# A change to a kernel

A Trainium2 kernel in Tile for eight cores. Each change is traced through the code before it is run; then its result is given, and at the end why.

## The inputs

From the reference program:

~~~python
kernel_name = 'mk_conv_preact_d2_conv_nhwc32_825e79'
~~~

The reference program's inputs, by name, type and shape, before any split over the cores:

~~~text
x: bfloat16 [16, 256, 32, 32]
L0_conv_pos_embedding: bfloat16 [1, 1024, 256]
L0_conv_w_qkv: bfloat16 [256, 384]
L0_conv_w_out: bfloat16 [128, 256]
L0_conv_b_out: bfloat16 [256]
L0_conv_w_ff1: bfloat16 [256, 128]
L0_conv_b_ff1: bfloat16 [128]
L0_conv_w_ff2: bfloat16 [128, 256]
L0_conv_b_ff2: bfloat16 [256]
L0_conv_g1: bfloat16 [256]
L0_conv_beta1: bfloat16 [256]
L0_conv_g2: bfloat16 [256]
L0_conv_beta2: bfloat16 [256]
L1_conv_rel_h: bfloat16 [1, 256, 1, 32]
L1_conv_rel_w: bfloat16 [1, 256, 32, 1]
L1_conv_gate_w: bfloat16 [256, 256, 3]
L1_conv_gate_b: bfloat16 [256]
L1_conv_in_proj_w: bfloat16 [1024, 256]
L1_conv_conv_w: bfloat16 [512, 1, 4]
L1_conv_conv_b: bfloat16 [512]
L1_conv_x_proj_w: bfloat16 [144, 512]
L1_conv_dt_proj_w: bfloat16 [512, 16]
L1_conv_dt_proj_b: bfloat16 [512]
L1_conv_A_log: bfloat16 [512, 64]
L1_conv_D: bfloat16 [512]
L1_conv_out_proj_w: bfloat16 [256, 512]
~~~

## The kernel

This version passes the check below.

~~~python
import concourse.bass as bass
from concourse import mybir
from concourse.masks import make_identity
BF = mybir.dt.bfloat16
F32 = mybir.dt.float32
AL = mybir.AluOpType
AF = mybir.ActivationFunctionType
AX = mybir.AxisListType
T = 32
TB = 128
L = 1024
CHUNKS = [(0, 12), (12, 20)] + [(t, T) for t in range(32, L, T)]
PLAN = [((34, 40, 46, 52, 58), 62, (74, 76, 79, 82, 85, 88, 91, 94, 101, 103, 105, 107, 110, 113), (115, 117, 119, 121, 123)),
        ((3, 7, 11, 15, 19), 24, (36, 39, 42, 46, 50, 54, 57, 61, 68, 71, 74, 77, 81, 84), (88, 92, 96, 100, 104))]
PIECES = [(t, 128) for t in range(0, 896, 128)] + [(896, 64), (960, 64)]
def input_shard_spec():
    return {"x": (("core_a", "core_b", "hbm"), None, None, None)}
def _rep(ap, dim, n):
    v = ap.unsqueeze(dim)
    shape = list(v.shape)
    shape[dim] = n
    return v.to_broadcast(shape)
def kernel(tc, ins, outs):
    nc = tc.nc
    ts = bass.ts
    V, S, P, G, Y = nc.vector, nc.scalar, nc.tensor, nc.gpsimd, nc.sync
    def I(k):
        for p in ("", "L0_conv_", "L1_conv_"):
            if p + k in ins:
                return ins[p + k]
        raise KeyError(k)
    pers_cm = tc.sbuf_pool(name="pers", bufs=1)
    pers = pers_cm.__enter__()
    dram_cm = tc.tile_pool(name="dr", bufs=1, space=bass.MemoryType.DRAM)
    dram = dram_cm.__enter__()
    ident = pers.tile([128, 128], BF, name="ident")
    make_identity(nc, ident[:])
    Bts = [pers.tile([128, TB], F32, name=f"Bt{k}") for k in range(2)]
    Czs = [pers.tile([128, TB, 2], BF, name=f"Cz{k}") for k in range(2)]
    WoT = pers.tile([128, 4, 256], BF, name="WoT")
    diagD = pers.tile([128, 4, 128], BF, name="diagD")
    x1 = pers.tile([128, 2, 2, L], BF, name="x1")
    xT = [dram.tile([2, 128, 512], BF, name=f"xT_{k}") for k in range(L // TB)]
    W = pers.tile([128, 8, 32, 64], BF, name="W")
    for t in Czs:
        V.memset(t[:], 0.0)
    wb_cm = tc.sbuf_pool(name="wb", bufs=1, side="right")
    wb = wb_cm.__enter__()
    wp_cm = tc.sbuf_pool(name="wp", bufs=1)
    wp = wp_cm.__enter__()
    ps_cm = tc.psum_pool(name="ps", bufs=3)
    ps = ps_cm.__enter__()
    def mm():
        return ps.tile([128, 512], F32, name="mm", tag="mm")
    def mt():
        return ps.tile([128, 512], F32, name="st", tag="st")
    def tp():
        return ps.tile([128, 1024], BF, name="mmt", tag="st" if side[0] is mt else "mm")
    def run(gen, n=1):
        if gen is not None:
            for _ in range(n):
                next(gen, None)
    def drain(gen):
        for _ in gen:
            pass
    order_cm = tc.manual_schedule(engines={mybir.EngineType.Activation, mybir.EngineType.Pool})
    order_cm.__enter__()
    S.preload_act_table_set("natural_log_exp_and_others")
    x_sb = wp.tile([128, 2, 2, L], BF, name="x_sb")
    xin = I("x")
    pos_sb = wp.tile([128, 8, 256], BF, name="pos_sb")
    for b in range(2):
        for ct in range(2):
            Y.dma_start(out=x_sb[:, ct, b, :], in_=xin[b, ts(ct, 128)].rearrange("c h w -> c (h w)"))
        if b == 0:
            Y.dma_start(out=pos_sb[:], in_=I("pos_embedding")[0].rearrange("(k p) c -> p k c", p=128))
    wqkv = wp.tile([128, 2, 384], BF, name="wqkv")
    S.dma_start(out=wqkv[:], in_=I("w_qkv")[:, :].rearrange("(k p) e -> p k e", p=128))
    def col(name, n, eng):
        t = wp.tile([128, n], BF, name=name + "_b")
        eng.dma_start(out=t[:], in_=I(name)[:].rearrange("(n p) -> p n", p=128), allow_slow_non_contiguous=True)
        f = wb.tile([128, n], F32, name=name + "_f")
        G.tensor_copy(f[:], t[:])
        return f
    def load(name, shape, view):
        t = wp.tile(shape, BF, name=name + "_w")
        Y.dma_start(out=t[:], in_=view)
        return t
    g1, be1 = col("g1", 2, S), col("beta1", 2, S)
    g2, be2 = col("g2", 2, Y), col("beta2", 2, Y)
    bout, bff2 = col("b_out", 2, Y), col("b_ff2", 2, Y)
    bff1 = col("b_ff1", 1, Y)
    wout = load("w_out", [128, 256], I("w_out")[:, :])
    wff1 = load("w_ff1", [128, 2, 128], I("w_ff1")[:, :].rearrange("(k p) e -> p k e", p=128))
    wff2 = load("w_ff2", [128, 256], I("w_ff2")[:, :])
    convw_b = load("conv_w", [128, 4, 4], I("conv_w")[:, 0, :].rearrange("(k p) t -> p k t", p=128))
    inw = load("in_proj_w", [128, 8, 256], I("in_proj_w")[:, :].rearrange("(k p) c -> p k c", p=128))
    gateb, convb, dtb, Dc = col("gate_b", 2, Y), col("conv_b", 4, Y), col("dt_proj_b", 4, Y), col("D", 4, Y)
    relh = load("rel_h", [128, 2, 32], I("rel_h")[0, :, 0, :].rearrange("(k p) w -> p k w", p=128))
    relw = load("rel_w", [128, 2, 32], I("rel_w")[0, :, :, 0].rearrange("(k p) w -> p k w", p=128))
    dtw = load("dt_proj_w", [128, 4, 16], I("dt_proj_w")[:, :].rearrange("(k p) r -> p k r", p=128))
    xpw = load("x_proj_w", [128, 512], I("x_proj_w")[0:128, :])
    xpw2 = wp.tile([16, 512], BF, name="xpw2")
    Y.dma_start(out=xpw2[:], in_=I("x_proj_w")[128:144, :])
    gatew = load("gate_w", [128, 2, 768], I("gate_w")[:, :, :].rearrange("(k p) c t -> p k (c t)", p=128))
    outw = load("out_proj_w", [128, 2, 512], I("out_proj_w")[:, :].rearrange("(k p) d -> p k d", p=128))
    alog = wp.tile([128, 8, 64], BF, name="alog")
    bint_b = wp.tile([128, 8], BF, name="bint_b")
    for b in range(2):
        Y.dma_start(out=alog[:].rearrange("(q b) j n -> q b j n", b=2)[:, b],
                    in_=I("A_log")[:, :].rearrange("(j q) n -> q j n", j=8))
        Y.dma_start(out=bint_b[:].rearrange("(q b) j -> q b j", b=2)[:, b],
                    in_=I("dt_proj_b")[:].rearrange("(j q) -> q j", j=8), allow_slow_non_contiguous=True)
    eps5 = wb.tile([128, 1], F32, name="eps5")
    V.memset(eps5[:], 1e-5)
    ones_g = wb.tile([128, 128], BF, name="ones_g")
    V.memset(ones_g[:], 1.0 / 16384)
    ones_c = wp.tile([128, 128], BF, name="ones_c")
    V.memset(ones_c[:], 1.0 / 256)
    ones = wp.tile([128, 128], BF, name="ones")
    V.memset(ones[:], 1.0)
    def hw(ap):
        return ap.rearrange("p (h w) -> p h w", w=32)
    def gn_half(src, b, q, m, squarer):
        sl = ts(q, 512)
        sq = wp.tile([128, 2, 512], BF, name="gn_sq", tag="gn_sq", bufs=2)
        V.tensor_tensor(out=sq[:, 0], in0=src[:, 0, b, sl], in1=src[:, 0, b, sl], op=AL.mult)
        if squarer is S:
            S.activation(sq[:, 1], src[:, 1, b, sl], AF.Square)
        else:
            V.tensor_tensor(out=sq[:, 1], in0=src[:, 1, b, sl], in1=src[:, 1, b, sl], op=AL.mult)
        for s in range(2):
            n = 0
            for ct in range(2):
                for z in range(2):
                    rhs = src[:, ct, b, q * 512 + z * 256:q * 512 + z * 256 + 256] if s == 0 else sq[:, ct, ts(z, 256)]
                    P.matmul(m[:, ts(s, 256)], lhsT=ones_g[:], rhs=rhs, start=q == 0 and n == 0, stop=q == 1 and n == 3, skip_group_check=True)
                    n += 1
    def gn_finish(m, out):
        st = wp.tile([128, 2, 16], F32, name="gn_st", tag="gn_st", bufs=2)
        V.tensor_reduce(out=st[:], in_=m[:].rearrange("p (s h g w) -> p s g h w", s=2, g=16, w=2), axis=AX.XY, op=AL.add)
        var = wp.tile([128, 16], F32, name="gn_var", tag="gn_var", bufs=2)
        V.tensor_tensor(out=var[:], in0=st[:, 0], in1=st[:, 0], op=AL.mult)
        V.tensor_tensor(out=var[:], in0=st[:, 1], in1=var[:], op=AL.subtract)
        V.tensor_scalar(out=var[:], in0=var[:], scalar1=0.0, scalar2=None, op0=AL.max)
        S.activation(var[:], var[:], AF.Ln, bias=eps5[:])
        S.activation(var[:], var[:], AF.Exp, scale=-0.5)
        yield
        V.tensor_copy(out[:, 0].rearrange("p (g w) -> p g w", w=2), _rep(var[:], 2, 2))
        V.scalar_tensor_tensor(out=out[:, 1].rearrange("p (g w) -> p g w", w=2), in0=_rep(st[:, 0], 2, 2), scalar=-1.0,
                               in1=_rep(var[:], 2, 2), op0=AL.mult, op1=AL.mult)
        yield
    side = [mt]
    def group_norm(src, b, out, squarer):
        m = side[0]()
        for q in range(2):
            gn_half(src, b, q, m, squarer)
        yield
        yield from gn_finish(m, out)
    def layer_norm(src, b, sl, dst, squarer, multiplier):
        sq = wp.tile([128, 2, 512], BF, name="ln_sq", tag="ln_sq", bufs=2)
        if squarer is S:
            S.activation(sq[:], src[:, :, b, sl], AF.Square)
        else:
            squarer.tensor_tensor(out=sq[:], in0=src[:, :, b, sl], in1=src[:, :, b, sl], op=AL.mult)
        mean = side[0]()
        for ct in range(2):
            P.matmul(mean[:], lhsT=ones_c[:], rhs=src[:, ct, b, sl], start=ct == 0, stop=ct == 1)
        m2 = wp.tile([128, 512], F32, name="ln_m2", tag="ln_m2", bufs=2)
        S.activation(m2[:], mean[:], AF.Square)
        yield
        e2 = side[0]()
        for ct in range(2):
            P.matmul(e2[:], lhsT=ones_c[:], rhs=sq[:, ct, :], start=ct == 0, stop=ct == 1)
        V.tensor_tensor(out=m2[:], in0=e2[:], in1=m2[:], op=AL.subtract)
        V.tensor_scalar(out=m2[:], in0=m2[:], scalar1=0.0, scalar2=None, op0=AL.max)
        S.activation(m2[:], m2[:], AF.Ln, bias=eps5[:])
        rs = wp.tile([128, 512], BF, name="ln_rs", tag="ln_rs", bufs=2)
        S.activation(rs[:], m2[:], AF.Exp, scale=-0.5)
        yield
        multiplier.tensor_tensor(out=dst[:, :, b, sl], in0=src[:, :, b, sl], in1=_rep(rs[:], 1, 2), op=AL.mult)
        yield
    gn1 = [wp.tile([128, 2, 32], BF, name=f"gn1_{b}") for b in range(2)]
    gn_first = group_norm(x_sb, 0, gn1[0], V)
    next(gn_first)
    posT = wp.tile([128, 2, L], BF, name="posT")
    for ct in range(2):
        t = tp()
        for k in range(8):
            P.transpose(t[:, ts(k, 128)], pos_sb[:, k, ts(ct, 128)], ident[:])
        S.copy(posT[:, ct, :], t[:])
    def center(w, g, n, name, E):
        wg = wp.tile([128, 2, n], BF, name=name + "_g")
        for k in range(2):
            E.tensor_scalar(out=wg[:, k, :], in0=w[:, k, :], scalar1=g[:, k:k + 1], scalar2=0.0, op0=AL.mult, op1=AL.add)
        m = mm()
        for k in range(2):
            P.matmul(m[:, :n], lhsT=ones_c[:], rhs=wg[:, k, :], start=k == 0, stop=k == 1)
        wc = wp.tile([128, 2, n], BF, name=name + "_c")
        for k in range(2):
            V.tensor_tensor(out=wc[:, k, :], in0=wg[:, k, :], in1=m[:, :n], op=AL.subtract)
        return wc
    def bias_of(w, be, lo, extra, name):
        beb = wp.tile([128, 2], BF, name=name + "_bb")
        V.tensor_copy(beb[:], be[:])
        m = mm()
        for k in range(2):
            P.matmul(m[:, 0:1], lhsT=w[:, k, lo:lo + 128], rhs=beb[:, k:k + 1], start=k == 0, stop=k == 1)
        t = wp.tile([128, 1], F32, name=name)
        if extra is None:
            V.tensor_copy(t[:], m[:, 0:1])
        else:
            V.tensor_tensor(out=t[:], in0=m[:, 0:1], in1=extra[:, 0:1], op=AL.add)
        return t
    wqkv_c = center(wqkv, g1, 384, "wqkv", V)
    qscale = 32 ** -0.5
    beb1 = wp.tile([128, 2], BF, name="beb1")
    V.tensor_copy(beb1[:], be1[:])
    wpad, bpad = [], []
    for n in range(2):
        pads = []
        for src in (wqkv_c, wqkv):
            t = wp.tile([128, 2, 4, 64], BF, name=f"wpad{n}{len(pads)}")
            V.memset(t[:], 0.0)
            V.tensor_copy(t[:, :, :, 0:32], src[:, :, ts(n, 128)].rearrange("p k (h e) -> p k h e", h=4))
            pads.append(t[:].rearrange("p k h e -> p k (h e)"))
        wpad.append(pads[0])
        m = mm()
        for pr in range(2):
            for k in range(2):
                P.matmul(m[:, pr:pr + 1], lhsT=pads[1][:, k, ts(pr, 128)], rhs=beb1[:, k:k + 1], start=k == 0, stop=k == 1)
        t = wp.tile([128, 2], F32, name=f"bpad{n}")
        if n == 0:
            V.tensor_scalar(out=t[:], in0=m[:, 0:2], scalar1=qscale, scalar2=None, op0=AL.mult)
        else:
            V.tensor_copy(t[:], m[:, 0:2])
            V.memset(t[32:33, :], 1.0)
            V.memset(t[96:97, :], 1.0)
        bpad.append(t)
    tok = wp.tile([128, 2, 2, L], BF, name="tok")
    tn = wp.tile([128, 2, 2, L], BF, name="tn")
    qT = wp.tile([128, 2, 2, L], BF, name="qT")
    kT = wp.tile([128, 2, 2, L], BF, name="kT")
    vv = wp.tile([128, 2, 8, 128], BF, name="vv")
    def front(b, gn, squarer, multiplier):
        yield from gn
        for q in range(2):
            sl = ts(q, 512)
            sc, sh = (_rep(_rep(gn1[b][:, n], 1, 16), 1, 2) for n in range(2))
            v4 = lambda ap: ap.rearrange("p c (h w) -> p c h w", w=32)
            p2 = wp.tile([128, 2, 512], BF, name="p2", tag="p2", bufs=2)
            (multiplier).tensor_tensor(out=v4(p2[:]), in0=v4(posT[:, :, sl]), in1=sh, op=AL.add)
            d = tok[:, :, b, sl]
            V.tensor_tensor(out=v4(d), in0=v4(x_sb[:, :, b, sl]), in1=sc, op=AL.mult)
            V.tensor_tensor(out=d, in0=d, in1=p2[:], op=AL.add)
            yield
        lns = [layer_norm(tok, b, ts(q, 512), tn, squarer, multiplier) for q in range(2)]
        if b == 0:
            for n in range(4):
                for ln in lns:
                    next(ln, None)
        for q in range(2):
            sl = ts(q, 512)
            if b == 1:
                yield from lns[q]
            for n, dst in enumerate((qT, kT)):
                for pr in range(2):
                    m = mt()
                    for ct in range(2):
                        P.matmul(m[:], lhsT=wpad[n][:, ct, ts(pr, 128)], rhs=tn[:, ct, b, sl], start=ct == 0, stop=ct == 1)
                    sc = qscale if n == 0 else 1.0
                    if b == 0 and pr == 1:
                        V.tensor_scalar(out=dst[:, pr, b, sl], in0=m[:], scalar1=sc, scalar2=bpad[n][:, pr:pr + 1], op0=AL.mult, op1=AL.add)
                    else:
                        S.activation(dst[:, pr, b, sl], m[:], AF.Identity, bias=bpad[n][:, pr:pr + 1], scale=sc)
                yield
            m = mm()
            for k in range(4):
                for ct in range(2):
                    P.matmul(m[:, ts(k, 128)], lhsT=tn[:, ct, b, q * 512 + k * 128:q * 512 + k * 128 + 128],
                             rhs=wqkv_c[:, ct, 256:384], start=ct == 0, stop=ct == 1)
            S.copy(vv[:, b, 4 * q:4 * q + 4, :], m[:].rearrange("p (k e) -> p k e", k=4))
            yield
    fr0 = front(0, gn_first, V, V)
    run(fr0, 2 + 2 + 2)
    convw = wp.tile([128, 4, 4], F32, name="convw")
    G.tensor_copy(convw[:], convw_b[:])
    wk = wp.tile([128, 4, 4, 256], BF, name="wk")
    for d in range(4):
        for k in range(4):
            G.tensor_scalar(out=wk[:, d, k, :], in0=inw[:, d, :], scalar1=convw[:, d, k:k + 1], scalar2=0.0, op0=AL.mult, op1=AL.add)
    dpad = wp.tile([128, 4, 2, 64], BF, name="dpad")
    G.memset(dpad[:], 0.0)
    for b in range(2):
        G.tensor_copy(dpad[:, :, b, 32 * b:32 * b + 16], dtw[:])
    prel = wp.tile([128, 2, 32, 32], BF, name="prel")
    for ct in range(2):
        for k in range(4):
            G.tensor_tensor(out=prel[:, ct, ts(k, 8)], in0=_rep(relh[:, ct], 1, 8), in1=_rep(relw[:, ct, ts(k, 8)], 2, 32), op=AL.add)
    bint = wb.tile([128, 8], F32, name="bint")
    G.tensor_copy(bint[:], bint_b[:])
    wzT = wb.tile([128, 2, 512], BF, name="wzT")
    wuT = wb.tile([128, 2, 4, 512], BF, name="wuT")
    wgT = wb.tile([128, 2, 3, 256], BF, name="wgT")
    xpT = wb.tile([128, 4, 144], BF, name="xpT")
    dtL = wb.tile([128, 4, 2, 64], BF, name="dtL")
    BL = wb.tile([128, 4, 2, 128], BF, name="BL")
    CL = wb.tile([128, 4, 2, 128], BF, name="CL")
    wdT = [wb.tile([64, 512], BF, name=f"wdT{b}") for b in range(2)]
    wint = wb.tile([64, 8, 64, 2], BF, name="wint")
    hgateb = wb.tile([128, 2], F32, name="hgateb")
    aexp = wp.tile([128, 8, 64], BF, name="aexp")
    def prepare():
        S.activation(aexp[:], alog[:], AF.Exp)
        gv = gatew[:].rearrange("p k (c t) -> p k t c", t=3)
        blocks = [(wzT[:, ct, :], [inw[:, 4 + k, ts(ct, 128)] for k in range(4)]) for ct in range(2)]
        blocks += [(wgT[:, ct, k, :], [gv[:, o, k, ts(ct, 128)] for o in range(2)]) for ct in range(2) for k in range(3)]
        blocks += [(WoT[:, k, :], [outw[:, o, ts(k, 128)] for o in range(2)]) for k in range(4)]
        blocks += [(xpT[:, k, :], [xpw[:, ts(k, 128)], xpw2[:, ts(k, 128)]]) for k in range(4)]
        blocks += [(wdT[b][:, :], [dpad[:, k, b, :] for k in range(4)]) for b in range(2)]
        blocks += [(wuT[:, ct, k, :], [wk[:, d, k, ts(ct, 128)] for d in range(4)]) for ct in range(2) for k in range(4)]
        for n, (o, srcs) in enumerate(blocks):
            t = tp()
            off = 0
            for z in srcs:
                w = z.shape[0]
                P.transpose(t[:z.shape[1], off:off + w], z, ident[:w, :w])
                off += w
            S.copy(o, t[:o.shape[0], :off])
            yield
        G.tensor_scalar(out=hgateb[:], in0=gateb[:], scalar1=0.5, scalar2=0.0, op0=AL.mult, op1=AL.add)
        for t in (dtL, BL, CL):
            G.memset(t[:], 0.0)
        for b in range(2):
            G.tensor_copy(dtL[:, :, b, 32 * b:32 * b + 16], xpT[:, :, 0:16])
            G.tensor_copy(BL[:, :, b, ts(b, 64)], xpT[:, :, 16:80])
            G.tensor_copy(CL[:, :, b, ts(b, 64)], xpT[:, :, 80:144])
            G.tensor_copy(wint[:, :, :, b], wdT[b][:].rearrange("r (j q) -> r j q", j=8))
        mask = wp.tile([128, 32], BF, name="mask")
        mask_f = wp.tile([128, 32], F32, name="mask_f")
        V.tensor_reduce(out=mask_f[:], in_=ident[:].rearrange("p (g m) -> p m g", g=4), axis=AX.X, op=AL.add)
        V.tensor_scalar(out=mask[:], in0=mask_f[:], scalar1=-1.0, scalar2=None, op0=AL.mult)
        for j in range(8):
            for z in range(4):
                G.tensor_tensor(out=W[:, j, ts(z, 8)], in0=_rep(mask[:, ts(z, 8)], 2, 64), in1=_rep(aexp[:, j, :], 1, 8), op=AL.mult)
                yield
        for k in range(4):
            G.tensor_scalar(out=diagD[:, k, :], in0=ident[:], scalar1=Dc[:, k:k + 1], scalar2=0.0, op0=AL.mult, op1=AL.add)
        yield
    pv_cm = tc.psum_pool(name="pv", bufs=1)
    pv = pv_cm.__enter__()
    vb = bias_of(wqkv, be1, 256, None, "vb")
    vbb = wp.tile([128, 1], BF, name="vbb")
    V.tensor_copy(vbb[:], vb[:])
    boute = wp.tile([128, 2], F32, name="boute")
    m = mm()
    for ct in range(2):
        P.matmul(m[:, ct:ct + 1], lhsT=wout[:, ts(ct, 128)], rhs=vbb[:], start=True, stop=True)
    V.tensor_tensor(out=boute[:], in0=m[:, 0:2], in1=bout[:], op=AL.add)
    wff1_c = center(wff1, g2, 128, "wff1", G)
    fb = bias_of(wff1, be2, 0, bff1, "fb")
    oT = wp.tile([128, 2, L], BF, name="oT")
    tok2 = tok
    acc = {}
    def maxima(u):
        b, qh = divmod(u, 2)
        mx = wp.tile([128, 4, 4, 2], F32, name="mx", tag="mx", bufs=2)
        for step in range(8):
            kh, qt = divmod(step, 4)
            q0 = qh * 512 + qt * 128
            for h in (1, 0, 3, 2):
                hs = ts(h % 2, 64)
                s = mm()
                P.matmul(s[:], lhsT=qT[hs, h // 2, b, q0:q0 + 128], rhs=kT[hs, h // 2, b, ts(kh, 512)], start=True, stop=True)
                V.tensor_reduce(out=mx[:, h, qt, kh:kh + 1], in_=s[:], axis=AX.X, op=AL.max)
                if h != 2 or step != 7:
                    yield
            if step == 7:
                m1 = wp.tile([128, 16], F32, name="m1", tag="m1", bufs=2)
                V.tensor_tensor(out=m1[:].rearrange("p (h q) -> p h q", h=4), in0=mx[:, :, :, 0], in1=mx[:, :, :, 1], op=AL.max)
                mb = wp.tile([128, 16], BF, name="mb", tag="mb", bufs=2)
                V.tensor_scalar(out=mb[:], in0=m1[:], scalar1=-1.0, scalar2=None, op0=AL.mult)
                yield
                yield
                t = tp()
                P.transpose(t[:16, 0:128], mb[:], ident[:])
                mr = wp.tile([16, 128], BF, name="mr", tag="mr", bufs=2)
                S.copy(mr[:], t[:16, 0:128])
                for h in range(4):
                    r = 64 * (h % 2) + 32
                    Y.dma_start(out=qT[r:r + 1, h // 2, b, ts(qh, 512)].rearrange("p (q k) -> p q k", q=4), in_=mr[4 * h:4 * h + 4, :])
        yield
    def attend(u):
        b, qh = divmod(u, 2)
        O = pv.tile([128, 512], F32, name="O", tag="O")
        SM = pv.tile([128, 512], F32, name="SM", tag="SM")
        acc[u] = (O, SM)
        prev = None
        for kt in range(9):
            cur = []
            for h in range(4):
                if kt < 8:
                    hs = ts(h % 2, 64)
                    s = mm() if u == 3 and h == 3 else mt()
                    P.matmul(s[:], lhsT=kT[hs, h // 2, b, ts(kt, 128)], rhs=qT[hs, h // 2, b, ts(qh, 512)], start=True, stop=True)
                    pr = wp.tile([128, 512], BF, name="pr", tag="pr", bufs=10)
                    S.activation(pr[:], s[:], AF.Exp)
                    cur.append(pr)
                    if h < 3:
                        yield
            if prev is not None:
                k = kt - 1
                for h in range(4):
                    hs = slice(32 * h, 32 * h + 32)
                    P.matmul(O[hs, :], lhsT=vv[:, b, k, hs], rhs=prev[h][:], start=k == 0, stop=k == 7)
                for h in range(4):
                    hs = slice(32 * h, 32 * h + 32)
                    P.matmul(SM[hs, :], lhsT=ones[:, 0:32], rhs=prev[h][:], start=k == 0, stop=k == 7)
            prev = cur
            yield
    def post(u, E):
        b, qh = divmod(u, 2)
        sl = ts(qh, 512)
        O, SM = acc.pop(u)
        rl = wp.tile([128, 512], F32, name="rl", tag="rl", bufs=1)
        S.activation(rl[:], SM[:], AF.Ln)
        S.activation(rl[:], rl[:], AF.Exp, scale=-1.0)
        V.tensor_tensor(out=oT[:, b, sl], in0=O[:], in1=rl[:], op=AL.mult)
        yield
        for ct in range(2):
            m = mm()
            P.matmul(m[:], lhsT=wout[:, ts(ct, 128)], rhs=oT[:, b, sl], start=True, stop=False)
            P.matmul(m[:], lhsT=ident[:], rhs=tok[:, ct, b, sl], start=False, stop=True)
            S.activation(tok2[:, ct, b, sl], m[:], AF.Identity, bias=boute[:, ct:ct + 1])
        yield
        yield from layer_norm(tok2, b, sl, tn, E, E)
    def feed(b, qs, bank):
        hid = []
        for q in qs:
            m = mm()
            for ct in range(2):
                P.matmul(m[:], lhsT=wff1_c[:, ct, :], rhs=tn[:, ct, b, ts(q, 512)], start=ct == 0, stop=ct == 1)
            hid.append(m)
        yield
        for n, m in enumerate(hid):
            hd = wp.tile([128, 512], BF, name="hd", tag="hd", bufs=2)
            S.activation(hd[:], m[:], AF.Gelu, bias=fb[:])
            hid[n] = hd
        S.preload_act_table_set("natural_log_exp_and_others")
        yield
        for q, hd in zip(qs, hid):
            sl = ts(q, 512)
            for ct in range(2):
                m = bank()
                P.matmul(m[:], lhsT=wff2[:, ts(ct, 128)], rhs=hd[:], start=True, stop=False)
                P.matmul(m[:], lhsT=ident[:], rhs=tok2[:, ct, b, sl], start=False, stop=False)
                P.matmul(m[:], lhsT=ident[:], rhs=x_sb[:, ct, b, sl], start=False, stop=True)
                if bank is mt and ct:
                    S.activation(x1[:, ct, b, sl], m[:], AF.Identity, bias=bff2[:, ct:ct + 1])
                else:
                    V.tensor_scalar(out=x1[:, ct, b, sl], in0=m[:], scalar1=bff2[:, ct:ct + 1], scalar2=None, op0=AL.add)
            yield
    gn2 = [wb.tile([128, 2, 32], BF, name=f"gn2_{b}") for b in range(2)]
    xs = wb.tile([128, 2, 2, L + 6], BF, name="xs")
    G.memset(xs[:, :, :, 0:4], 0.0)
    G.memset(xs[:, :, :, L + 4:L + 6], 0.0)
    def second_input(b, E):
        for lo, hi in ((0, 5), (5, 32)):
            n = hi - lo
            rows = lambda ap: ap.rearrange("p c (h w) -> p c h w", w=32)
            sc, sh = (_rep(_rep(gn2[b][:, k], 1, n), 1, 2) for k in range(2))
            d = rows(xs[:, :, b, 4 + 32 * lo:4 + 32 * hi])
            F = V if lo == 0 else E
            F.tensor_tensor(out=d, in0=rows(x1[:, :, b, 32 * lo:32 * hi]), in1=sc, op=AL.mult)
            F.tensor_tensor(out=d, in0=d, in1=sh, op=AL.add)
            F.tensor_tensor(out=d, in0=d, in1=prel[:, :, lo:hi, :], op=AL.add)
            yield
    def residual0():
        yield from feed(0, (0, 1), mm)
        yield from group_norm(x1, 0, gn2[0], S)
        yield from second_input(0, V)
    def residual1():
        yield from feed(1, (0,), mm)
        gn_half(x1, 1, 0, gnm, S)
        yield
    AHEAD = 10
    fr1 = front(1, group_norm(x_sb, 1, gn1[1], S), S, G)
    prep = prepare()
    posts = res0 = None
    mg = mg_prev = ag = ag_prev = None
    for g in range(32 + AHEAD):
        if g == 8:
            order_cm.__exit__(None, None, None)
            order_cm = tc.manual_schedule(engines={mybir.EngineType.Activation, mybir.EngineType.Pool, mybir.EngineType.PE})
            order_cm.__enter__()
        if g == 4:
            drain(fr0)
        if g == AHEAD:
            side[0] = mm
        if g == 16:
            drain(fr1)
        if g == 32:
            mg, mg_prev = None, mg
        if g < 32 and g % 8 == 0:
            mg, mg_prev = maxima(g // 8), mg
        if g >= AHEAD and (g - AHEAD) % 8 == 0:
            u = (g - AHEAD) // 8
            ag_prev = ag
            ag = attend(u)
        for h in range(4):
            run(ag)
            run(mg)
            if h > 1:
                run(mg_prev)
            if h == 1 and ag_prev is not None:
                drain(ag_prev)
                ag_prev = None
                if posts is not None:
                    drain(posts)
                posts = post(u - 1, G)
            if h == 2:
                run(prep, 3 if g < AHEAD else 2)
            if h % 2:
                run(fr0)
        if g > 1:
            run(fr1, 2 - g % 2)
        run(posts)
        if g == AHEAD + 16 + 6:
            drain(posts)
            posts = None
            res0 = residual0()
        if g == 37:
            drain(res0)
            drain(posts)
            posts = None
            gnm = mm()
            res0 = residual1()
        run(res0)
    drain(ag)
    drain(prep)
    drain(res0)
    drain(post(3, V))
    drain(feed(1, (1,), mt))
    gn_half(x1, 1, 1, gnm, S)
    pv_cm.__exit__(None, None, None)
    p0_cm = tc.psum_pool(name="p0", bufs=2)
    p0 = p0_cm.__enter__()
    u0 = wb.tile([128, 4, 2, TB], BF, name="u0")
    banks = [p0.tile([128, 2, 2, TB], F32, name="u0m", tag="u0m") for _ in range(2)]
    def project_image(b):
        for d in range(4):
            n = 0
            for c in range(4):
                for ct in range(2):
                    P.matmul(banks[d // 2][:, d % 2, b, :], lhsT=wuT[:, ct, c, ts(d, 128)], rhs=xs[:, ct, b, 1 + c:1 + c + TB], start=n == 0, stop=n == 7)
                    n += 1
    project_image(0)
    drain(gn_finish(gnm, gn2[1]))
    S.preload_act_table_set("silu_and_others")
    drain(second_input(1, G))
    project_image(1)
    for d in range(4):
        S.activation(u0[:, d], banks[d // 2][:, d % 2], AF.Silu, bias=convb[:, d:d + 1])
    p0_cm.__exit__(None, None, None)
    ps_cm.__exit__(None, None, None)
    wp_cm.__exit__(None, None, None)
    pw_cm = tc.sbuf_pool(name="pw", bufs=1)
    pw = pw_cm.__enter__()
    fins = {n: pw.tile([128, 2, 2, n], BF, name=f"fin{n}") for n in sorted({n for _, n in PIECES})}
    sp_cm = tc.sbuf_pool(name="sp", bufs=2)
    sp = sp_cm.__enter__()
    pa_cm = tc.psum_pool(name="pa", bufs=2)
    pa = pa_cm.__enter__()
    def bank():
        return pa.tile([128, 512], F32, name="pre", tag="pre")
    blk = {}
    def project(k):
        t0 = k * TB
        r = blk.setdefault(k, {})
        u = r["u"] = sp.tile([128, 4, 2, TB], BF, name="u", tag="u")
        for dp in range(2):
            m = bank()
            for dd in range(2):
                d = 2 * dp + dd
                n = 0
                for c in range(4):
                    for ct in range(2):
                        o = 4 + t0 - 3 + c
                        P.matmul(m[:, ts(dd, 256)], lhsT=wuT[:, ct, c, ts(d, 128)], rhs=xs[:, ct, :, o:o + TB], start=n == 0, stop=n == 7)
                        n += 1
                yield
                S.activation(u[:, d].rearrange("p b t -> p (b t)"), m[:, ts(dd, 256)], AF.Identity, bias=convb[:, d:d + 1])
        yield
    def project_gates(k):
        t0 = k * TB
        r = blk.setdefault(k, {})
        sz = r["sz"] = sp.tile([128, 4, 2, TB], BF, name="sz", tag="sz")
        for dp in range(2):
            m = bank()
            for dd in range(2):
                d = 2 * dp + dd
                for ct in range(2):
                    P.matmul(m[:, ts(dd, 256)], lhsT=wzT[:, ct, ts(d, 128)], rhs=xs[:, ct, :, 4 + t0:4 + t0 + TB], start=ct == 0, stop=ct == 1)
            yield
            S.copy(sz[:, 2 * dp:2 * dp + 2].rearrange("p d b t -> p (d b t)"), m[:])
        cx = r["cx"] = sp.tile([128, 2, 2, TB], BF, name="cx", tag="cx")
        m = bank()
        for o in range(2):
            n = 0
            for c in range(3):
                for ct in range(2):
                    st = 4 + t0 - 1 + c
                    P.matmul(m[:, ts(o, 256)], lhsT=wgT[:, ct, c, ts(o, 128)], rhs=xs[:, ct, :, st:st + TB], start=n == 0, stop=n == 5)
                    n += 1
            yield
            S.activation(cx[:, o].rearrange("p b t -> p (b t)"), m[:, ts(o, 256)], AF.Identity, bias=hgateb[:, o:o + 1], scale=0.5)
        yield
    def activate(k):
        if k * TB < L:
            u = blk[k]["u"]
            S.activation(u[:], u[:], AF.Silu)
        if k > 0:
            sz, cx = blk[k - 1]["sz"], blk[k - 1]["cx"]
            S.activation(sz[:], sz[:], AF.Silu)
            S.activation(cx[:], cx[:], AF.Tanh)
    def finish_gate(k):
        cx = blk[k]["cx"]
        G.tensor_scalar(out=cx[:], in0=cx[:], scalar1=0.5, scalar2=0.5, op0=AL.mult, op1=AL.add)
    def project_rest(k):
        r = blk[k]
        u = r["u"]
        m = bank()
        for kind, Lw, mp in ((2, dtL, 64), (0, BL, 128), (1, CL, 128)):
            n = 0
            for b in range(2):
                for d in range(4):
                    P.matmul(m[:mp, ts(kind, TB)], lhsT=Lw[:, d, b, :], rhs=u[:, d, b, :], start=n == 0, stop=n == 7)
                    n += 1
        yield
        dtT = sp.tile([64, TB], BF, name="dtT", tag="dtT")
        S.copy(dtT[:], m[:64, ts(2, TB)])
        S.copy(Bts[k % 2][:], m[:, 0:TB])
        for b in range(2):
            S.copy(Czs[k % 2][ts(b, 64), :, b], m[ts(b, 64), ts(1, TB)])
        yield
        di_f = sp.tile([128, 8, TB], F32, name="di_f", tag="di_f", bufs=1)
        for jj in range(2):
            m = bank()
            for j4 in range(4):
                P.matmul(m[:, ts(j4, TB)], lhsT=wint[:, 4 * jj + j4].rearrange("r q b -> r (q b)"), rhs=dtT[:], start=True, stop=True)
            yield
            for j4 in range(4):
                j = 4 * jj + j4
                S.activation(di_f[:, j, :], m[:, ts(j4, TB)], AF.Identity, bias=bint[:, j:j + 1])
        xx = sp.tile([128, 4, 2, TB], BF, name="xx", tag="xx", bufs=1)
        for dp in range(2):
            m = bank()
            for dd in range(2):
                for b in range(2):
                    P.matmul(m[:, ts(2 * dd + b, TB)], lhsT=wdT[b][:, ts(2 * dp + dd, 128)], rhs=dtT[:], start=True, stop=True)
            yield
            for dd in range(2):
                d = 2 * dp + dd
                S.activation(xx[:, d].rearrange("p b t -> p (b t)"), m[:, ts(dd, 256)], AF.Identity, bias=dtb[:, d:d + 1])
        yield
        dint = r["dint"] = sp.tile([128, 8, TB], BF, name="dint", tag="dint")
        S.activation(dint[:], di_f[:], AF.Softplus)
        S.activation(xx[:], xx[:], AF.Softplus)
        yield
        for d in range(4):
            (V if k == 0 else G).tensor_tensor(out=xx[:, d], in0=xx[:, d], in1=u[:, d], op=AL.mult)
            yield
        t = pa.tile([128, 2, 512], BF, name="pret", tag="pre")
        for b in range(2):
            for d in range(4):
                P.transpose(t[:, b, ts(d, 128)], xx[:, d, b, :], ident[:])
        yield
        xt = sp.tile([128, 2, 512], BF, name="xt", tag="xt", bufs=1)
        S.copy(xt[:], t[:])
        S.dma_start(out=xT[k][:].rearrange("b t d -> t b d"), in_=xt[:])
        yield
    def first_rest():
        S.preload_act_table_set("softplus")
        u = u0
        r = blk[0] = {"u": u}
        m = bank()
        n = 0
        for d in range(4):
            for b in range(2):
                P.matmul(m[:64, 0:TB], lhsT=dtL[:, d, b, :], rhs=u[:, d, b, :], start=n == 0, stop=n == 7)
                n += 1
        dtT = sp.tile([64, TB], BF, name="dtT", tag="dtT")
        V.tensor_copy(dtT[:], m[:64, 0:TB])
        mi, mx = (pa.tile([128, 8, TB], F32, name="arg", tag="arg") for _ in range(2))
        dint = r["dint"] = sp.tile([128, 8, TB], BF, name="dint", tag="dint")
        xx = sp.tile([128, 4, 2, TB], BF, name="xx", tag="xx", bufs=1)
        for d in range(4):
            for b in range(2):
                P.matmul(mx[:, 2 * d + b, :], lhsT=wdT[b][:, ts(d, 128)], rhs=dtT[:], start=True, stop=True)
            S.activation(xx[:, d], mx[:, 2 * d:2 * d + 2, :], AF.Softplus, bias=dtb[:, d:d + 1])
            V.tensor_tensor(out=xx[:, d], in0=xx[:, d], in1=u[:, d], op=AL.mult)
        for j in range(8):
            P.matmul(mi[:, j, :], lhsT=wint[:, j].rearrange("r q b -> r (q b)"), rhs=dtT[:], start=True, stop=True)
            S.activation(dint[:, j, :], mi[:, j, :], AF.Softplus, bias=bint[:, j:j + 1])
        S.preload_act_table_set("natural_log_exp_and_others")
        t = pa.tile([128, 2, 512], BF, name="pret", tag="pre")
        xt = sp.tile([128, 2, 512], BF, name="xt", tag="xt", bufs=1)
        for b in range(2):
            for d in range(4):
                P.transpose(t[:, b, ts(d, 128)], xx[:, d, b, :], ident[:])
            V.tensor_copy(xt[:, b], t[:, b])
            Y.dma_start(out=xT[0][b], in_=xt[:, b])
        for kind, Lw in ((1, BL), (2, CL)):
            n = 0
            for b in range(2):
                for d in range(4):
                    P.matmul(m[:, ts(kind, TB)], lhsT=Lw[:, d, b, :], rhs=u[:, d, b, :], start=n == 0, stop=n == 7)
                    n += 1
        V.tensor_copy(Bts[0][:], m[:, ts(1, TB)])
        for b in range(2):
            V.tensor_copy(Czs[0][ts(b, 64), :, b], m[ts(b, 64), ts(2, TB)])
    def make_decay_piece(at, c, q):
        t0, n = CHUNKS[c]
        j, hh = q // 2, q % 2
        dint = blk[t0 // TB]["dint"]
        lo = t0 % TB
        t = pa.tile([128, 2, 16, T], F32, name="arg", tag="arg")
        for i in range(16):
            for g2 in range(2):
                g = 2 * hh + g2
                P.matmul(t[:, g2, i, :n], lhsT=W[32 * g:32 * g + 32, j, 2 * i:2 * i + 2, :].rearrange("p a n -> p (a n)"),
                         rhs=dint[32 * g:32 * g + 32, j, lo:lo + n], start=True, stop=True)
        S.activation(at[:, :n, 32 * q:32 * q + 32].rearrange("p t (a i) -> p t a i", a=2),
                     t[:, :, :, :n].rearrange("p a i t -> p t a i"), AF.Exp)
    def new_a():
        return sp.tile([128, T, 512], BF, name="a", tag="a", bufs=2)
    first_rest()
    a_cur = new_a()
    for q in range(16):
        make_decay_piece(a_cur, 0, q)
    ov = outs[0][:, :, :, :].rearrange("(r b) (o p) h w -> o b p r (h w)", b=2, p=128)
    h = [None, None]
    yps = xb = a_nxt = None
    ci = 0
    done = 0
    piece = iter(PIECES)
    cur_piece = None
    sent = None
    def finish_piece(sent, last=False):
        (p0, pn), cm, cc, recv, every = sent
        cc.wait_inc(recv, 16, acquire=[every[:]])
        cm.__exit__(None, None, None)
        ev = every[:].rearrange("p r (o b t) -> o b p r t", o=2, b=2)
        for o in range(2):
            for b in range(2):
                (Y if last and b else S).dma_start(out=ov[o, b][:, :, p0:p0 + pn], in_=ev[o, b])
    gates0 = project_gates(0)
    def segment_end(t, now, yps, cur_piece):
        nonlocal sent
        last = t == L - 1
        E = V if last else G
        yg = sp.tile([128, 4, 2, 64], BF, name="yg", tag="yg", bufs=1)
        tb = t % TB
        sl = slice(tb - 63, tb + 1)
        if last:
            V.tensor_tensor(out=yg[:], in0=yps[:].rearrange("p d t b -> p d b t"), in1=now["sz"][:, :, :, sl], op=AL.mult)
        else:
            S.copy(yg[:], yps[:].rearrange("p d t b -> p d b t"))
            yield
            for d in range(4):
                G.tensor_tensor(out=yg[:, d], in0=yg[:, d], in1=now["sz"][:, d, :, sl], op=AL.mult)
        yield
        op = bank()
        opv = op[:, 0:256].rearrange("p (o b t) -> p o b t", o=2, b=2)
        for o in range(2):
            for d in range(4):
                P.matmul(opv[:, o], lhsT=WoT[:, d, ts(o, 128)], rhs=yg[:, d], start=d == 0, stop=d == 3)
        xm = sp.tile([128, 2, 2, 64], BF, name="xm", tag="xm", bufs=1)
        if last:
            V.tensor_tensor(out=xm[:], in0=opv, in1=now["cx"][:, :, :, sl], op=AL.mult)
        else:
            yield
            S.copy(xm[:], opv)
            yield
            G.tensor_tensor(out=xm[:], in0=xm[:], in1=now["cx"][:, :, :, sl], op=AL.mult)
        f0 = t - 63 - cur_piece[0]
        pn = cur_piece[1]
        fin = fins[pn]
        E.tensor_tensor(out=fin[:, :, :, f0:f0 + 64], in0=xm[:], in1=x1[:, :, :, t - 63:t + 1], op=AL.add)
        if t + 1 == sum(cur_piece):
            if sent is not None:
                finish_piece(sent)
            every = dram.tile([128, 8, 4 * pn], BF, name=f"every{t}")
            cm = tc.collective(replica_groups=[list(range(8))], shared_outs=[every[:]], sems=1)
            cc = cm.__enter__()
            (recv,) = cc.sems
            cc.remote_dma_broadcast_einops(every[:], fin[:].rearrange("p o b t -> p (o b t)"), remote_sem=recv, repeat="R p f -> S p R f")
            sent = (cur_piece, cm, cc, recv, every)
        yield
    seg = None
    for t in range(L):
        tl = t - CHUNKS[ci][0]
        if tl == CHUNKS[ci][1]:
            ci += 1
            tl = 0
            a_cur = a_nxt
        if tl == 0:
            a_nxt = new_a() if ci + 1 < len(CHUNKS) else None
            done = 0
        if t % TB == 0:
            kn = t // TB + 1
            more = t + TB < L
            first = project(kn) if more else None
            rest = project_rest(kn) if more else None
            gates = project_gates(kn) if more else None
            blk.pop(t // TB - 1, None)
        now = blk[t // TB]
        tb = t % TB
        if t % 4 == 0:
            xb = sp.tile([128, 4, 512], BF, name="xb", tag="xb", bufs=3)
            for b in range(2):
                src = xT[t // TB][b, tb:tb + 4, :].rearrange("t d -> (t d)").unsqueeze(0).to_broadcast([64, 2048])
                Y.dma_start(out=xb[ts(b, 64)].rearrange("p t d -> p (t d)"), in_=src)
        if t % 64 == 0:
            yps = pa.tile([128, 4, 64, 2], F32, name="yps", tag="yps")
            for d in range(4):
                P.matmul(yps[:, d].rearrange("p t b -> p b t"), lhsT=diagD[:, d, :], rhs=now["u"][:, d, :, tb:tb + 64], start=d == 0, stop=False, skip_group_check=True)
        bt = sp.tile([128, 512], BF, name="bt", tag="bt", bufs=6)
        G.tensor_scalar(out=bt[:], in0=xb[:, t % 4, :], scalar1=Bts[t // TB % 2][:, tb:tb + 1], scalar2=0.0, op0=AL.mult, op1=AL.add)
        nh = [None, None]
        g = [None, None]
        if t == 0:
            for z in range(2):
                nh[z] = bt[:, ts(z, 256)]
        else:
            for z in range(2):
                g[z] = sp.tile([128, 256], BF, name=f"g{z}", tag=f"g{z}", bufs=2)
                V.tensor_tensor(out=g[z][:], in0=a_cur[:, tl, ts(z, 256)], in1=h[z], op=AL.mult)
            for z in range(2):
                hn = sp.tile([128, 256], BF, name=f"h{z}", tag=f"h{z}", bufs=12)
                V.tensor_tensor(out=hn[:], in0=g[z][:], in1=bt[:, ts(z, 256)], op=AL.add)
                nh[z] = hn[:]
        h = nh
        if a_nxt is not None:
            n = CHUNKS[ci][1]
            n = n if n < T else 24
            want = (16 * (tl + 1) + n - 1) // n
            while done < min(want, 16):
                make_decay_piece(a_nxt, ci + 1, done)
                done += 1
        for d in range(4):
            P.matmul(yps[:, d, t % 64, :], lhsT=h[d // 2][:, ts(d % 2, 128)], rhs=Czs[t // TB % 2][:, tb, :], start=False, stop=True, skip_group_check=True)
        at_u, at_f, at_r, at_z = PLAN[0 if t < TB else 1]
        if tb in at_u:
            run(first)
        if t in (37, 43, 49, 55, 60):
            run(gates0)
        if tb == at_f:
            activate(kn)
        if tb == at_f + 8:
            finish_gate(kn - 1)
        if tb in at_r:
            run(rest)
        if tb in at_z:
            run(gates)
        if sent is not None and t == sent[0][0] + sent[0][1] + 61:
            finish_piece(sent)
            sent = None
        if t % 64 == 63:
            if cur_piece is None:
                cur_piece = next(piece)
            seg = segment_end(t, now, yps, cur_piece)
            if t + 1 == sum(cur_piece):
                cur_piece = None
        if t % 64 in (2, 11, 19, 22, 33) or t == L - 1:
            run(seg, 5 if t == L - 1 else 1)
    finish_piece(sent, True)
    order_cm.__exit__(None, None, None)
    pa_cm.__exit__(None, None, None)
    sp_cm.__exit__(None, None, None)
    pw_cm.__exit__(None, None, None)
    wb_cm.__exit__(None, None, None)
    dram_cm.__exit__(None, None, None)
    pers_cm.__exit__(None, None, None)
~~~

## The check

Each version is built for the chip and then run in the instruction-level simulator with its race detector on. The run must end, and the outputs must be finite and agree with the reference within bounds. A version can fail by a data race, a semaphore race, a deadlock, NaN or inf, wrong values, a read of memory that it has not written, or a refusal by the build. The simulator fills memory that was never written with NaN and refuses most reads of bytes that still belong to an earlier tile. Tile gives a tile its slot at its first write; tiles of one tag take their slots in the order in which the code first writes them, while other ready work may be reordered; a deadlock over slots is found when the kernel is built.

## Change 1, to the kernel above

~~~diff
--- before.py
+++ after.py
@@ -9,7 +9,7 @@
 T = 32
 TB = 128
 L = 1024
-CHUNKS = [(0, 12), (12, 20)] + [(t, T) for t in range(32, L, T)]
+CHUNKS = [(0, 10), (10, 14), (24, 24), (48, 28), (76, 26), (102, 26)] + [(t, T) for t in range(128, L, T)]
 PLAN = [((34, 40, 46, 52, 58), 62, (74, 76, 79, 82, 85, 88, 91, 94, 101, 103, 105, 107, 110, 113), (115, 117, 119, 121, 123)),
         ((3, 7, 11, 15, 19), 24, (36, 39, 42, 46, 50, 54, 57, 61, 68, 71, 74, 77, 81, 84), (88, 92, 96, 100, 104))]
 PIECES = [(t, 128) for t in range(0, 896, 128)] + [(896, 64), (960, 64)]
@@ -336,6 +336,7 @@
             G.tensor_copy(BL[:, :, b, ts(b, 64)], xpT[:, :, 16:80])
             G.tensor_copy(CL[:, :, b, ts(b, 64)], xpT[:, :, 80:144])
             G.tensor_copy(wint[:, :, :, b], wdT[b][:].rearrange("r (j q) -> r j q", j=8))
+    def build_w():
         mask = wp.tile([128, 32], BF, name="mask")
         mask_f = wp.tile([128, 32], F32, name="mask_f")
         V.tensor_reduce(out=mask_f[:], in_=ident[:].rearrange("p (g m) -> p m g", g=4), axis=AX.X, op=AL.add)
@@ -486,6 +487,7 @@
     AHEAD = 10
     fr1 = front(1, group_norm(x_sb, 1, gn1[1], S), S, G)
     prep = prepare()
+    wgen = build_w()
     posts = res0 = None
     mg = mg_prev = ag = ag_prev = None
     for g in range(32 + AHEAD):
@@ -519,11 +521,12 @@
                     drain(posts)
                 posts = post(u - 1, G)
             if h == 2:
-                run(prep, 3 if g < AHEAD else 2)
+                run(prep, 3)
+                if g > 13:
+                    run(wgen, 2)
             if h % 2:
                 run(fr0)
-        if g > 1:
-            run(fr1, 2 - g % 2)
+        run(fr1)
         run(posts)
         if g == AHEAD + 16 + 6:
             drain(posts)
@@ -538,6 +541,7 @@
         run(res0)
     drain(ag)
     drain(prep)
+    drain(wgen)
     drain(res0)
     drain(post(3, V))
     drain(feed(1, (1,), mt))
@@ -557,7 +561,7 @@
     project_image(0)
     drain(gn_finish(gnm, gn2[1]))
     S.preload_act_table_set("silu_and_others")
-    drain(second_input(1, G))
+    drain(second_input(1, V))
     project_image(1)
     for d in range(4):
         S.activation(u0[:, d], banks[d // 2][:, d % 2], AF.Silu, bias=convb[:, d:d + 1])
@@ -697,10 +701,12 @@
         for d in range(4):
             for b in range(2):
                 P.matmul(mx[:, 2 * d + b, :], lhsT=wdT[b][:, ts(d, 128)], rhs=dtT[:], start=True, stop=True)
+        for j in range(8):
+            P.matmul(mi[:, j, :], lhsT=wint[:, j].rearrange("r q b -> r (q b)"), rhs=dtT[:], start=True, stop=True)
+        for d in range(4):
             S.activation(xx[:, d], mx[:, 2 * d:2 * d + 2, :], AF.Softplus, bias=dtb[:, d:d + 1])
             V.tensor_tensor(out=xx[:, d], in0=xx[:, d], in1=u[:, d], op=AL.mult)
         for j in range(8):
-            P.matmul(mi[:, j, :], lhsT=wint[:, j].rearrange("r q b -> r (q b)"), rhs=dtT[:], start=True, stop=True)
             S.activation(dint[:, j, :], mi[:, j, :], AF.Softplus, bias=bint[:, j:j + 1])
         S.preload_act_table_set("natural_log_exp_and_others")
         t = pa.tile([128, 2, 512], BF, name="pret", tag="pre")
@@ -708,8 +714,10 @@
         for b in range(2):
             for d in range(4):
                 P.transpose(t[:, b, ts(d, 128)], xx[:, d, b, :], ident[:])
+        for b in range(2):
             V.tensor_copy(xt[:, b], t[:, b])
             Y.dma_start(out=xT[0][b], in_=xt[:, b])
+        yield
         for kind, Lw in ((1, BL), (2, CL)):
             n = 0
             for b in range(2):
@@ -719,6 +727,25 @@
         V.tensor_copy(Bts[0][:], m[:, ts(1, TB)])
         for b in range(2):
             V.tensor_copy(Czs[0][ts(b, 64), :, b], m[ts(b, 64), ts(2, TB)])
+        yield
+    def decay_pieces(at, c):
+        t0, n = CHUNKS[c]
+        dint = blk[t0 // TB]["dint"]
+        lo = t0 % TB
+        if n > 16:
+            for q in range(16):
+                make_decay_piece(at, c, q)
+                yield
+            return
+        for j in range(8):
+            t = pa.tile([128, 4, 16, 16], F32, name="arg", tag="arg")
+            for i in range(16):
+                for g in range(4):
+                    P.matmul(t[:, g, i, :n], lhsT=W[32 * g:32 * g + 32, j, 2 * i:2 * i + 2, :].rearrange("p a n -> p (a n)"),
+                             rhs=dint[32 * g:32 * g + 32, j, lo:lo + n], start=True, stop=True)
+            S.activation(at[:, :n, 64 * j:64 * j + 64].rearrange("p t (g i) -> p g i t", g=4), t[:, :, :, :n], AF.Exp)
+            yield
+            yield
     def make_decay_piece(at, c, q):
         t0, n = CHUNKS[c]
         j, hh = q // 2, q % 2
@@ -734,10 +761,12 @@
                      t[:, :, :, :n].rearrange("p a i t -> p t a i"), AF.Exp)
     def new_a():
         return sp.tile([128, T, 512], BF, name="a", tag="a", bufs=2)
-    first_rest()
+    rest0 = first_rest()
+    next(rest0)
     a_cur = new_a()
-    for q in range(16):
-        make_decay_piece(a_cur, 0, q)
+    for q, _ in enumerate(decay_pieces(a_cur, 0)):
+        if q == 3:
+            drain(rest0)
     ov = outs[0][:, :, :, :].rearrange("(r b) (o p) h w -> o b p r (h w)", b=2, p=128)
     h = [None, None]
     yps = xb = a_nxt = None
@@ -807,6 +836,7 @@
         if tl == 0:
             a_nxt = new_a() if ci + 1 < len(CHUNKS) else None
             done = 0
+            pieces = decay_pieces(a_nxt, ci + 1) if a_nxt is not None else None
         if t % TB == 0:
             kn = t // TB + 1
             more = t + TB < L
@@ -846,7 +876,7 @@
             n = n if n < T else 24
             want = (16 * (tl + 1) + n - 1) // n
             while done < min(want, 16):
-                make_decay_piece(a_nxt, ci + 1, done)
+                run(pieces)
                 done += 1
         for d in range(4):
             P.matmul(yps[:, d, t % 64, :], lhsT=h[d // 2][:, ts(d % 2, 128)], rhs=Czs[t // TB % 2][:, tb, :], start=False, stop=True, skip_group_check=True)
@@ -857,7 +887,7 @@
             run(gates0)
         if tb == at_f:
             activate(kn)
-        if tb == at_f + 8:
+        if tb == at_f + 16:
             finish_gate(kn - 1)
         if tb in at_r:
             run(rest)
~~~

### Trace

1. The hunks, in diff order.
 - `CHUNKS`: block 0 is cut 10, 14, 24, 28, 26, 26, then pieces of 32.
 - `build_w()` is split out of `prepare()`; it touches `mask`, `aexp`, `W`, `diagD`.
 - `wgen = build_w()` is run two at a time for g > 13 and drained after the loop; `prep` always runs 3.
 - `run(fr1)` happens once every g from 0, touching tags `st`, `mm`, `p2`, `ln_*`.
 - `second_input(1, V)` moves from G to V.
 - `first_rest` issues the `mi` matmuls earlier, splits the transposes from the copies, and gains two yields.
 - `decay_pieces` is new: an `arg` tile of [128, 4, 16, 16] for n <= 16, four row groups per tile.
 - Startup uses `next(rest0)`, then drains `rest0` at q == 3.
 - The main loop runs `pieces` in place of `make_decay_piece`.
 - `finish_gate` moves from `at_f + 8` to `at_f + 16`.

2. `CHUNKS`: 0+10=10, 10+14=24, 24+24=48, 48+28=76, 76+26=102, 102+26=128. There is no gap, no chunk crosses a block of 128, and every n is at most T=32, so `a` [128, 32, 512] holds each one. Question: is `dint` of block 1 present when chunk 6 is first prepared? At t=102, tl=0, want=(16+25)//26=1, so `pieces` starts and evaluates `blk[1]["dint"]`. `project_rest(1)` sets `r["dint"]` in its eighth call: its yields come after the first matmuls, after `Czs`, after two `jj` trips, after two `dp` trips and after the loop, which makes seven. The eighth entry of `PLAN[0][2]` is 94. Since 94 < 102, the key exists. In later blocks the last chunk starts at tb=96 and the eighth call is at 57.

3. `prepare` / `build_w`. The block list holds 2+6+4+4+2+8=26 yields. At three calls per g the 27th call falls in g=8, and that call runs the tail writing `dtL`, `BL`, `CL`, `wint`. `tp()` still takes tag `st`, because `side[0]` changes only at g=10. `aexp` is written in the first `prep` call at g=0, long before `wgen` at g=14. `build_w` has 32+1 yields, so at two per g from 14 it ends by about g=30, and `drain(wgen)` follows. `W` and `diagD` are in `pers`, read only later, and `mask` lives in `wp`, still open. Nothing is lost.

4. `fr1`. Its yields are 3 for the group norm, 2 for the tokens and 2*6 after that: 17. Sixteen calls run at g=0..15, and `if g == 16: drain(fr1)` ends it before `maxima(2)` reads `qT` of b=1. Could slots run out? The group-norm tile takes an `st` slot at g=0 and is read by `tensor_reduce` at g=1. The `tp()` and `mt()` users in between read their tiles at once, so at most two of three slots are live in program order. `post(0)` starts at g=18, after the drain, so the `ln_*` tags do not interleave with it. No cycle.

5. `second_input(1, V)`: the operands are SBUF bf16, legal on V, and `F` is V for both halves. `prel` and `gn2[1]` are written earlier. Closed.

6. `first_rest`. `m` holds one `pre` slot across the yield, and `t` holds the other until its copies. `mx` and `mi` are each 8*128*4=4096 B, two banks, filling the four `arg` banks. Moving the `mi` matmuls up needs no extra slot. All use K=64 from partition 0, so one row tile. `xx` is complete before the transposes. At the first yield `blk[0]["dint"]` is set, so `decay_pieces(a_cur, 0)` finds it. The drain at q == 3 writes `Bts[0]` and `Czs[0]` before the t loop. Pool `pa` stays at 2+4+2=8 banks.

7. `decay_pieces` counts. For n <= 16 there are eight j with two yields each, so 16 calls cover it and the last write comes in call 15. At tl=n-1 want reaches 16. For chunk 2 and later n > 16, and 16 calls make 16 pieces. Column order: the old column is 32q+16a+i with q=2j+hh, giving 64j+16(2hh+a)+i; the new one is 64j+16g+i. These match. The read `t[:, :, :, :n]` covers only the columns written.

8. `decay_pieces` banks. `t` is F32 [128, 4, 16, 16]: g steps 16*16*4=1024 B, i steps 64 B. So g=0,1 lie in the first 2 KiB bank and g=2,3 in the second. The writes are `P.matmul(t[:, g, i, :n], lhsT=W[32 * g:32 * g + 32, ...], rhs=dint[32 * g:32 * g + 32, ...])`. K=32 starting at partition 32g puts each on row tile 32g, with outputs on all 128 partitions.
 First trip, j=0, i=0, n=10: g=0 writes bytes 0..39 of bank 0 from row tile 0. The next instruction, g=1, writes bytes 1024..1063 of the same bank from row tile 32. Then g=2 and g=3 write bank 1 from row tiles 64 and 96.
 Middle trip, i=7: bytes 448 and 1472 of bank 0, again from row tiles 0 and 32. Last trip, i=15, j=7: 960 and 1984, the same pair.
 Question: does anything order g=0 against g=1?

9. The two are TensorE instructions issued back to back with no other engine between them. The Trainium skill (TensorE: Matmul & The Clock Gate) says matmuls on different row groups run concurrently, starting about 4 ns apart. They complete in program order, but their streams overlap. Its PSUM page says different row tiles may not access the same bank at the same time, that software must keep them apart, and that such writes into one bank × quadrant raise a collision at four or more fp32 columns. Here there are 10 or 14 columns in all four quadrants. Tile gives a pair on TensorE queue order only, and its stated exception is exactly row tiles sharing a bank.
 The older path does not have this: in [128, 2, 16, T], g2 steps 16*32*4=2048 B, one bank per row tile, and hh=1 goes to another tile. That path remains for n > 16. The suspicion stands for chunks 0 and 1.

10. Could `start=True` also harm values? It clears bits in the bank, not data, and nothing accumulates in `t`, so no separate fault arises there.

11. `finish_gate`. In block 0 it runs at 62+16=78. Tanh is at 62, and the first reader of `cx` is the fifth call of `segment_end` at t=97. In later blocks it runs at 40, with the first segment at tb=63. Ordered.

12. Weighing. The `CHUNKS`, generator and gate changes hold. The forecast rests on the packed `arg` tile. From the first decay piece before t=0, neighbouring matmuls of row tiles 0 and 32 write one PSUM bank with nothing ordering them, on every schedule. The expected failure is a PSUM bank conflict reported as a race, ahead of any value comparison. The remaining doubt is whether the detector models row tiles.

Verdict before the run: it fails with a data race (chance of passing: 14 in 100).

### Result

The version failed with a data race.

~~~text
concourse.bass_interp.WorkerRaceCondition: Worker process crashed during simulation: 1 (exit code 1), 2 (exit code 1), 3 (exit code 1), 4 (exit code 1), 5 (exit code 1), 6 (exit code 1), 7 (exit code 1), 8 (exit code 1)
Worker 1 raised bass_rust.PsumBankConflict: PSUM bank conflict (core 0): PE WRITE(arg_2430) and the earlier PE WRITE(arg_2430) both use PSUM bank 2, partitions 0-31, and nothing orders them: the earlier instruction is PE instruction #1862 and engine PE is only synchronized with PE instructions through #1844. PSUM collision: two Tensor Engine matmuls from different row tiles (stationary operands at SBUF partitions 0 and 32, tiling mode 32x128) write the same PSUM bank quadrant (partitions 0-127 and 0-127) without ordering. The PE array runs different row tiles of one tiling mode concurrently; o [cut]
Prior Instruction I-2431 :  PE Matmult wait:S[Activation_88]>=247 out=[dt.float32@arg_2430_set:[[1024, 128], [1, 10]]] in=[dt.bfloat16@dint_2380_set:[[1024, 32], [1, 10]], dt.bfloat16@W_119_set:[[16384, 32], [1, 128]]] start_tensor_calc=True stop_tensor_calc=True tile_size=(32, 128) tile_position=(0, 0) ldweights=False  layer=timed_kernel
Current Instruction I-2432 :  PE Matmult out=[dt.float32@arg_2430_set+256:[[1024, 128], [1, 10]]] in=[dt.bfloat16@dint_2380_set+32768:[[1024, 32], [1, 10]], dt.bfloat16@W_119_set+524288:[[16384, 32], [1, 128]]] start_tensor_calc=True stop_tensor_calc=True tile_size=(32, 128) tile_position=(32, 0) ldweights=False  layer=timed_kernel
Prior Instruction Traceback:
File "kernel.py", line 767, in kernel
for q, _ in enumerate(decay_pieces(a_cur, 0)):
File "kernel.py", line 744, in decay_pieces
P.matmul(t[:, g, i, :n], lhsT=W[32 * g:32 * g + 32, j, 2 * i:2 * i + 2, :].rearrange("p a n -> p (a n)"),
~~~

## Trying a fix

Steps 8 and 9 found this: I-2431 at `arg_2430_set`, position (0, 0), and I-2432 at `+256`, position (32, 0), both write bank 2. The repair gives each row tile its own bank; pairing two `j` per tile keeps eight exponentials.

~~~diff
--- before.py
+++ after.py
@@ -738,11 +738,16 @@
                 yield
             return
-        for j in range(8):
-            t = pa.tile([128, 4, 16, 16], F32, name="arg", tag="arg")
-            for i in range(16):
-                for g in range(4):
-                    P.matmul(t[:, g, i, :n], lhsT=W[32 * g:32 * g + 32, j, 2 * i:2 * i + 2, :].rearrange("p a n -> p (a n)"),
-                             rhs=dint[32 * g:32 * g + 32, j, lo:lo + n], start=True, stop=True)
-            S.activation(at[:, :n, 64 * j:64 * j + 64].rearrange("p t (g i) -> p g i t", g=4), t[:, :, :, :n], AF.Exp)
+        for q in range(8):
+            jp, hh = divmod(q, 2)
+            t = pa.tile([128, 32, 2, 16], F32, name="arg", tag="arg")
+            for jj in range(2):
+                j = 2 * jp + jj
+                for i in range(16):
+                    for g2 in range(2):
+                        g = 2 * hh + g2
+                        P.matmul(t[:, 16 * g2 + i, jj, :n], lhsT=W[32 * g:32 * g + 32, j, 2 * i:2 * i + 2, :].rearrange("p a n -> p (a n)"),
+                                 rhs=dint[32 * g:32 * g + 32, j, lo:lo + n], start=True, stop=True)
+            S.activation(at[:, :n, 128 * jp:128 * jp + 128].rearrange("p t (j x) -> p j x t", j=2)[:, :, 32 * hh:32 * hh + 32, :],
+                         t[:, :, :, :n].rearrange("p x j t -> p j x t"), AF.Exp)
             yield
             yield
~~~

The index `16 * g2 + i` steps 128 bytes, so `g2` steps 2048: each bank has one row tile, and each tile still takes 4096 bytes. The output column is 128jp+64jj+32hh+16g2+i, equal to 64j+16g+i. Eight tiles and sixteen yields remain. The new risk is the view with three free dimensions. A second fault hidden behind the first race is the larger doubt. Chance of passing: 85 in 100.

The patched version passed the check.

The run confirms that the two-bank layout and the view with three free dimensions build and give right values; the patched version was not run on a chip. The patch cures the fault. It keeps eight exponentials per short chunk and gives up filling one tile from all four row groups. No run tested the change's other hunks alone.

## Why change 1 failed

The deciding rule comes from the Trainium skill (PSUM — Partial Sum Buffer): matmuls of different row tiles may not access one PSUM bank × quadrant at the same time, and software must keep them apart. Before the change, `[128, 2, 16, T]` gave each `g2` a bank of its own. A chip would be harmed: the page measures error 1004 at four or more fp32 columns per matmul, and these chunks write 10 or 14.

The trace in hindsight. Steps 8 and 9 decided it: they computed the stride that put row tiles 0 and 32 in one bank, and said that queue order does not separate them.

Step 2 is false in "the eighth call is at 57". The later-block list runs 36, 39, 42, 46, 50, 54, 57, 61, so the eighth is at 61. That is still below 96, so the conclusion stands.

The doubt in step 12, "whether the detector models row tiles", is settled: it does. The first run stopped before the t loop and showed nothing of the other hunks there; the patched version passed with them in place.

To carry over. When a change repacks a PSUM tile that matmuls from different row tiles fill, compute the byte stride between the outputs of the row tiles. Where they write the same quadrants in one tiling mode, give each row tile its own 2 KiB bank, or have the later write wait for the earlier one to complete: TensorE queue order alone does not keep their writes apart.
